# A change to a kernel

A Trainium2 kernel in raw Bass. Each change is traced through the code before it is run; then its result is given, and at the end why.

## The inputs

From the reference program:

~~~python
kernel_name = 'mk_xattn_ffn_d1_seqx_r4_1ec210'
~~~

The reference program's inputs, by name, type and shape:

~~~text
x: float32 [4, 512, 512]
ctx_512: float32 [4, 1601, 128]
L0_xattn_Wq: float32 [2048, 512]
L0_xattn_w_kc_q: float32 [16, 128, 384]
L0_xattn_w_kc_kv: float32 [16, 128, 128]
L0_xattn_W_qr: float32 [16, 384, 64]
L0_xattn_W_kr: float32 [16, 128, 64]
L0_xattn_Wo: float32 [512, 2048]
L0_ffn_router_w: float32 [512, 8]
L0_ffn_router_b: float32 [8]
L0_ffn_expert_w: float32 [8, 512, 512]
L0_ffn_expert_b: float32 [8, 512]
L0_ffn_proj_w: float32 [512, 512]
L0_ffn_proj_b: float32 [512]
L0_ffn_norm_w: float32 [512]
~~~

## The kernel

This version passes the check below. Parts that the changes do not touch are left out, as marked.

~~~python
from contextlib import ExitStack
import numpy as np
import concourse.bass as bass
from concourse import mybir
F32 = mybir.dt.float32
F32R = mybir.dt.float32r
U32 = mybir.dt.uint32
ACT = mybir.ActivationFunctionType
ALU = mybir.AluOpType
AX = mybir.AxisListType
P = 128
B, S, D = 4, 512, 512
L, C = 1601, 128
H, K, CQ, R = 16, 128, 384, 64
E = 8
LT = (L + P - 1) // P
LR = L - (LT - 1) * P
ST = S // P
KD = D // P
QT = CQ // P
CH = 402
CHUNKS = [(c * CH, min(CH, L + 1 - c * CH), min(CH, L - c * CH)) for c in range(4)]
GROUPS = [range(4 * g, min(4 * g + 4, LT)) for g in range(4)]
HW = S // 2
NT = B * ST
LN_EPS, RMS_EPS = 1e-5, 1e-6
# ... lines 27 to 32 stand in the diff
    def has(self, d):
        return self.h is None or 0 <= self.h + d < H
def heads_of(eng, b, step, first=True, last=True):
    n0 = b * H
    for h in (0, 1):
        step(Place(h, n0 + h, h % 2, stored=None if first else b))
    with eng.Fori(1, H // 2 - 1) as i:
        for p in (0, 1):
            step(Place(None, n0 + i * 2 + p, p))
    for h in range(H - 2, H + 1):
        step(Place(h, n0 + h, h % 2, next_batch=None if last else b + 1))
def batches(eng, step):
    step(0, True, False)
    with eng.Fori(1, B - 1) as b:
        step(b, False, False)
    step(B - 1, False, True)
def pairs(eng, step):
    for p in (0, 1):
        step(0, p, p, True)
    with eng.Fori(1, H // 2) as i:
        for p in (0, 1):
            step(i, p, i * 2 + p, False)
def build(nc, x, kv, w_first, w_fold, w_score, router_w, router_b, expert_w, expert_b, proj_w,
          proj_b, norm_w, rope_q, rope_k, iota, out):
    with ExitStack() as ctx:
        sem = lambda name: ctx.enter_context(nc.semaphore(name))
        x1_dram = nc.dram_tensor("x1_scratch", (P, NT, D), F32).ap()
        fold_g = nc.dram_tensor("g_scratch", (H, P, CQ), F32).ap()
        fold_o = nc.dram_tensor("wo_scratch", (H, P, D), F32).ap()
        folds_stored = sem("folds_stored")
        x1_stored = sem("x1_stored")
# ... lines 64 to 74 stand in the diff
    score_in = [sb(f"score_in{p}", [R, CQ + C]) for p in (0, 1)]
    fold_out = [sb(f"fold_out{p}", [P, CQ + D]) for p in (0, 1)]
    bank = [mem.enter_context(nc.psum_tensor(f"fold_ps{i}", [P, 512], F32)) for i in range(4)]
    loaded, made_g, made_o = [sem("fold_loaded0"), sem("fold_loaded1")], sem("made_g"), sem("made_o")
    copied_g, copied_o = sem("copied_g"), sem("copied_o")
    with nc.Block() as block:
        @block.sync
        def _(sp):
            def step(i, p, n, first):
                if p == 0 and not first:
                    sp.wait_ge(made_o, i * 2)
                sp.dma_start(fold_in[p][:], w_fold[bass.ds(n, 1)].rearrange("a p n -> (a p) n")).then_inc(loaded[p], 16)
                sp.dma_start(score_in[p][:], w_score[bass.ds(n, 1)].rearrange("a p n -> (a p) n")).then_inc(loaded[p], 16)
            pairs(sp, step)
        @block.tensor
        def _(pe):
            def step(i, p, n, first):
# ... lines 92 to 95 left out
                for m in range(QT):
                    mm = nc.tensor.matmul(bank[2 * p][:, m * P:(m + 1) * P], score_in[p][:, m * P:(m + 1) * P],
                                          score_in[p][:, CQ:CQ + C], start=True, stop=True)
                mm.then_inc(made_g, 1)
                nc.tensor.matmul(bank[2 * p + 1][:], fold_in[p][:, 0:C], fold_in[p][:, C:C + D],
# ... lines 101 to 103 left out
        def _(dve):
            def step(i, p, n, first):
# ... lines 106 to 108 left out
                nc.vector.tensor_copy(fold_out[p][:, 0:CQ], bank[2 * p][:, 0:CQ]).then_inc(copied_g, 1)
            pairs(dve, step)
        @block.scalar
        def _(act):
            def step(i, p, n, first):
# ... lines 114 to 116 left out
                nc.scalar.activation(fold_out[p][:, CQ:CQ + D], bank[2 * p + 1][:], ACT.Copy).then_inc(copied_o, 1)
                act.wait_ge(copied_o, n + 1)
                act.wait_ge(copied_g, n + 1)
                act.dma_start(fold_g[bass.ds(n, 1)].rearrange("a p n -> (a p) n"), fold_out[p][:, 0:CQ]).then_inc(folds_stored, 16)
# ... lines 121 to 153 stand in the diff
    sums = sb("sums", [P, 2, ST, 4])
    rsum = sb("rsum", [P, 1])
    recip = sb("recip", [P, 2, ST])
    stats = sb("stats", [P, ST, 6])
    mv = sb("mv", [P, ST, 2])
    var = sb("var", [P, ST])
    std = sb("std", [P, ST])
    rstd = sb("rstd", [P, ST])
    with ExitStack() as shared:
        sh = lambda name, shape: shared.enter_context(nc.sbuf_tensor(name, shape, F32))
        kv_r, kv_t = sh("kv_r", [P, LT, C]), sh("kv_t", [P, LT, C])
    eT = [pair(f"eT{f}", [P, LT, HW]) for f in (0, 1)]
    psum = lambda name, shape: mem.enter_context(nc.psum_tensor(name, shape, F32))
    score_bank = psum("score_bank", [P, 4, 512])
    turn_bank = [psum(f"turn_bank{i}", [P, 4, P]) for i in (0, 1)]
    ctx_bank = psum("ctx_bank", [P, S])
    item_bank = psum("item_bank", [P, 512])
    tables_in, kv_loaded, x_in = sem("tables_in"), sem("kv_loaded"), sem("x_in")
    rotary_in = sem("rotary_in")
    wq_loaded, wr_loaded, wo_loaded = sem("wq_loaded"), sem("wr_loaded"), sem("wo_loaded")
    ident_zero, ident_ready, pad_ready = sem("ident_zero"), sem("ident_ready"), sem("pad_ready")
    stat_made, var_ready, eps_added, std_ready, rstd_ready, xn_ready = (sem("stat_made"), sem("var_ready"),
        sem("eps_added"), sem("std_ready"), sem("rstd_ready"), sem("xn_ready"))
    kv_mult, kv_roped, kv_hi, kv_lo = sem("kv_mult"), sem("kv_roped"), sem("kv_hi"), sem("kv_lo")
    pro_turned, pro_hi, pro_lo = sem("pro_turned"), sem("pro_hi"), sem("pro_lo")
    wq_hi, wq_lo, wo_hi, wo_lo = sem("wq_hi"), sem("wq_lo"), sem("wo_hi"), sem("wo_lo")
    wr_hi, wr_lo = sem("wr_hi"), sem("wr_lo")
    scores_ready, max_part, nmax_ready = sem("scores_ready"), sem("max_part"), sem("nmax_ready")
    exp_done, sum_done, recip_done = sem("exp_done"), sem("sum_done"), sem("recip_done")
    e_turned, e_hi, e_lo = sem("e_turned"), sem("e_hi"), sem("e_lo")
    pv_done, ctx_hi, ctx_lo = sem("pv_done"), sem("ctx_hi"), sem("ctx_lo")
    qa_ready, qa_hi, qa_lo = sem("qa_ready"), sem("qa_hi"), sem("qa_lo")
    qb_ready, rope_mult, rope_sum = sem("qb_ready"), sem("rope_mult"), sem("rope_sum")
    rope_hi, rope_lo = sem("rope_hi"), sem("rope_lo")
    qc_ready, qc_hi, qc_lo = sem("qc_ready"), sem("qc_hi"), sem("qc_lo")
    op_ready, op_done = sem("op_ready"), sem("op_done")
    f32 = lambda ap: ap.bitcast(F32)
    with nc.Block() as block:
        @block.sync
        def _(sp):
            one = lambda t, h: t[bass.ds(h, 1)].rearrange("a p n -> (a p) n")
            def load_inputs(b, first):
                if not first:
                    sp.wait_ge(op_done, b * 64 - 60)
                sp.dma_start(x_next[:], x[bass.ds(b, 1)].rearrange("a (t p) d -> p (a t) d", p=P)).then_inc(x_in, 16)
                if first:
                    sp.dma_start(trig_k[:], rope_k).then_inc(rotary_in, 16)
                sp.wait_ge(pad_ready, b + 1)
                kv_b = kv[bass.ds(b, 1)]
                sp.dma_start(kv_in[:, 0:LT - 1, :], kv_b[:, 0:(LT - 1) * P].rearrange("a (t p) c -> p (a t) c", p=P)).then_inc(kv_loaded, 16)
                sp.dma_start(kv_in[0:LR, LT - 1, :], kv_b[:, (LT - 1) * P:L].rearrange("a p c -> (a p) c")).then_inc(kv_loaded, 16)
            def load_weights(b, first, last):
                def load_query(h, free):
                    if free is not None:
                        sp.wait_ge(wq_lo, free)
                    sp.dma_start(wq_in[:], one(w_first, h)[:, 0:D]).then_inc(wq_loaded, 16)
                def load_rotary(h, free):
                    if free is not None:
                        sp.wait_ge(wr_lo, free)
                    sp.dma_start(wr_in[:, 0:CQ], one(w_first, h)[:, D:WQ]).then_inc(wr_loaded, 16)
                    sp.dma_start(wr_in[:, CQ:2 * CQ], one(fold_g, h)).then_inc(wr_loaded, 16)
                def load_out(h, free):
                    if free is not None:
                        sp.wait_ge(wo_lo, free)
                    sp.dma_start(wo_in[:], one(fold_o, h)).then_inc(wo_loaded, 16)
                n0 = b * H
# ... lines 220 to 227 left out
                with sp.Fori(2, H - 2) as h:
# ... lines 229 to 231 left out
                load_rotary(H - 1, n0 + H - 1)
                load_out(H - 3, n0 + H - 3)
                load_out(H - 2, n0 + H - 2)
                if not last:
                    load_inputs(b + 1, False)
                load_out(H - 1, n0 + H - 1)
            load_inputs(0, True)
            sp.dma_start(cos_q[:], rope_q[0]).then_inc(tables_in, 16)
# ... lines 240 to 245 stand in the diff
            pool.wait_ge(ident_zero, 1)
            nc.gpsimd.affine_select(out=ident[:], in_=ident[:], compare_op=ALU.not_equal, fill=1.0, base=0,
                                    pattern=[[-1, P]], channel_multiplier=1).then_inc(ident_ready, 1)
            def low(out, full, high):
                return nc.gpsimd.tensor_tensor(out, full, f32(high), ALU.subtract)
            def first_low(n):
                pool.wait_ge(wq_hi, n + 1)
                low(wq[1][:], wq_in[:], wq[0][:]).then_inc(wq_lo, 1)
            def rotary_low(n):
                pool.wait_ge(wr_hi, n + 1)
                low(wr[1][:], wr_in[:], wr[0][:]).then_inc(wr_lo, 1)
            def rope(n, m):
                pool.wait_ge(rope_mult, n * 3 + max(2, m + 1))
                nc.gpsimd.tensor_tensor(straight[:, m, :], straight[:, m, :], turned_q[:, m, :], ALU.add).then_inc(rope_sum, 1)
            def rope_low(n, m):
                pool.wait_ge(rope_hi, n * 3 + (m + 1))
                low(qr[1][:, m, :], straight[:, m, :], qr[0][:, m, :]).then_inc(rope_lo, 1)
            def head(at):
# ... lines 264 to 266 left out
                if at.has(-1):
                    pool.wait_ge(wo_hi, n)
                    low(wo[1][:], wo_in[:], wo[0][:]).then_inc(wo_lo, 1)
                if at.has(2):
                    first_low(n + 2)
                if at.has(1):
                    rope(n + 1, 0)
                    rope(n + 1, 1)
                    rope_low(n + 1, 0)
                    rope_low(n + 1, 1)
                    rope(n + 1, 2)
                    rope_low(n + 1, 2)
            def batch(b, first, last):
                n0 = b * H
# ... lines 281 to 286 stand in the diff
        def _(pe):
            def split_product(out, w, xx, first, last):
                nc.tensor.matmul(out, w[0], xx[0], start=first, stop=False)
                nc.tensor.matmul(out, w[0], xx[1], start=False, stop=False)
                return nc.tensor.matmul(out, w[1], xx[0], start=False, stop=last)
            def chain_a(n, part):
                if part[0] == 0:
                    pe.wait_ge(wq_lo, n + 1)
                for k in part:
                    w = [t[:, k * P:(k + 1) * P] for t in wq]
                    mm = split_product(item_bank[:], w, [t[:, k, :] for t in xnT], k == 0, k == KD - 1)
                if part[-1] == KD - 1:
# ... lines 299 to 307 left out
            def chain_c(n):
                pe.wait_ge(rope_mult, n * 3 + 3)
                for m in range(QT):
                    if m != 1:
                        pe.wait_ge(rope_lo, n * 3 + max(2, m + 1))
                    w = [t[:, CQ + m * P:CQ + (m + 1) * P] for t in wr]
                    mm = split_product(item_bank[:], w, [t[:, m, :] for t in qr], m == 0, m == QT - 1)
                mm.then_inc(qc_ready, 1)
            def scores(at, t, c):
                lo, width, _ = CHUNKS[c]
                if t == 0 and c == 0:
                    pe.wait_ge(qc_lo, at.n + 1)
                if t > 0 or at.h != 0:
                    pe.wait_ge(exp_done, at.n * 16 + (4 * t + c - 3))
                q = [w[:, t * P:(t + 1) * P] for w in qc[at.p]]
                split_product(score_bank[:, c, 0:width], q, [k[:, lo:lo + width] for k in kvT], True, True).then_inc(scores_ready, 1)
            def turn(n, h, t, g, added=None):
                if g < 3:
                    last_key = min((GROUPS[g][-1] + 1) * P, L)
# ... lines 327 to 329 left out
                if added is not None:
                    pe.wait_ge(op_done, added)
                for i, lt in enumerate(GROUPS[g]):
                    rows = min(P, L - lt * P)
                    mm = nc.tensor.transpose(turn_bank[g % 2][0:rows, i, :], e32[t % 2][:, lt * P:lt * P + rows], ident[:])
                mm.then_inc(e_turned, 1)
            def context(n, half, part, first=False):
# ... lines 337 to 342 left out
                for lt in range(LT):
                    rows = min(P, L - lt * P)
                    mm = nc.tensor.matmul(out, kvl[kp][0:rows, lt, :], eT[half][ep][0:rows, lt, :],
                                          start=(part == 0 and lt == 0), stop=(part == 2 and lt == LT - 1))
                if part == 2:
                    mm.then_inc(pv_done, 1)
            def project(at, j):
# ... lines 350 to 359 left out
                split_product(out, [t[:, j * P:(j + 1) * P] for t in ctxT], [t[:] for t in wo], True, True).then_inc(op_ready, 1)
            def outputs_before(n, t, bank, any_before):
                before, heads = (t - 1, 1) if t > 0 else (ST - 1, 2)
                those = [j for j in range(ST) if OUT_STAGE[j] == before and j % 2 == bank]
                return n * 4 + (those[-1] + 1 - heads * 4) if those and any_before else None
            def head(at):
                n = at.n
                for t in range(ST):
                    for c in range(4):
# ... lines 369 to 372 left out
                        if t == 0 and at.has(-1):
                            turn(n - 1, None, ST - 1, c, outputs_before(n, 0, c, at.has(-2)))
                    if t == 0:
                        if at.has(-1):
                            context(n - 1, 0, 2)
                        if at.has(1):
                            chain_a(n + 1, range(0, KD))
# ... lines 380 to 405 left out
            def turn_inputs(b, first, g):
# ... lines 407 to 414 left out
                else:
                    if g == 4:
                        pe.wait_ge(kv_roped, b * 2 + 2)
                    for i, lt in enumerate(GROUPS[g - 4]):
                        mm = nc.tensor.transpose(turn_bank[g % 2][:, i, :], kv_r[:, lt, :], ident[:])
                mm.then_inc(pro_turned, 1)
            def batch(b, first, last):
                n0 = b * H
# ... lines 423 to 425 left out
                chain_a(n0, range(KD))
# ... lines 427 to 436 left out
        def _(act):
            def hi(out, in_):
                return nc.scalar.activation(out, in_, ACT.Copy)
            def chain_hi(n, m):
                act.wait_ge(rope_sum, n * 3 + (m + 1))
                hi(qr[0][:, m, :], straight[:, m, :]).then_inc(rope_hi, 1)
            def turn_hi(n, h, t, g):
# ... lines 444 to 448 left out
                hi(eT[half][0][0:rows, 4 * g:4 * g + k, (t % 2) * P:(t % 2 + 1) * P], turn_bank[g % 2][0:rows, 0:k, :]).then_inc(e_hi, 1)
            def query_weights_hi(n, first=False):
# ... lines 451 to 453 left out
                hi(wq[0][:], wq_in[:]).then_inc(wq_hi, 1)
            def rotary_weights_hi(n, first=False):
# ... lines 456 to 458 left out
                hi(wr[0][:], wr_in[:]).then_inc(wr_hi, 1)
            def context_hi(n, half):
                act.wait_ge(pv_done, n * 2 + (half + 1))
                cols = slice(half * HW, (half + 1) * HW)
                hi(ctxT[0][:, cols], ctx_bank[:, cols]).then_inc(ctx_hi, 1)
            def head(at):
                n = at.n
                for t in range(ST):
                    if t == 2 and at.has(-1):
                        context_hi(n - 1, 1)
                    for g in range(4):
                        if t > 0 and at.has(0):
                            turn_hi(n, at.h, t - 1, g)
                        if t == 0 and at.has(-1):
                            turn_hi(n - 1, None, ST - 1, g)
# ... lines 474 to 482 left out
                    if t == 0 and at.h == H and at.next_batch is not None:
                        norm_root(at.next_batch)
                    if t == 3 and at.has(1):
                        act.wait_ge(qc_ready, n + 2)
                        hi(qc[1 - at.p][0][:], item_bank[:]).then_inc(qc_hi, 1)
                    if at.has(0):
                        act.wait_ge(nmax_ready, n * 4 + (t + 1))
                        for c, (lo, _, width) in enumerate(CHUNKS):
                            nc.scalar.activation(e32[t % 2][:, lo:lo + width], score_bank[:, c, 0:width], ACT.Exp,
                                                 bias=nmax[:, at.p, t:t + 1],
                                                 accum_out=sums[:, at.p, t, c:c + 1]).then_inc(exp_done, 1)
                    if t == 0 and at.has(1):
                        act.wait_ge(qa_ready, n + 2)
                        hi(qk[0][:], item_bank[:]).then_inc(qa_hi, 1)
                    if t == 1 and at.has(-1):
# ... lines 498 to 500 left out
                        hi(wo[0][:], wo_in[:]).then_inc(wo_hi, 1)
# ... lines 502 to 506 left out
            def inputs_hi(b, g):
                act.wait_ge(pro_turned, b * 8 + (g + 1))
                if g < 4:
                    hi(xnT[0][:, :, g * P:(g + 1) * P], turn_bank[g % 2][:]).then_inc(pro_hi, 1)
                else:
                    k = len(GROUPS[g - 4])
                    lo = GROUPS[g - 4][0] * P
                    hi(kvT[0][:, lo:lo + k * P], turn_bank[g % 2][:, 0:k, :].rearrange("p k c -> p (k c)")).then_inc(pro_hi, 1)
            def batch(b, first, last):
                n0 = b * H
                query_weights_hi(n0, first)
                rotary_weights_hi(n0, first)
                if not first:
                    act.wait_ge(op_done, n0 * 4)
                    act.dma_start(x1_dram[:, bass.ds(b * ST - ST, ST), :], x1[:]).then_inc(x1_stored, 16)
                act.wait_ge(kv_mult, b * 3 + 3)
                for g in range(4):
                    inputs_hi(b, g)
                act.wait_ge(qa_ready, n0 + 1)
                hi(qk[0][:], item_bank[:]).then_inc(qa_hi, 1)
# ... lines 527 to 535 stand in the diff
                act.wait_ge(qc_ready, n0 + 1)
                hi(qc[0][0][:], item_bank[:]).then_inc(qc_hi, 1)
                act.wait_ge(kv_lo, b + 1)
                heads_of(act, b, head, first, last)
            norm_root(0)
            batches(act, batch)
            act.wait_ge(op_done, B * H * 4)
            act.dma_start(x1_dram[:, B * ST - ST:B * ST, :], x1[:]).then_inc(x1_stored, 16)
        @block.vector
        def _(dve):
            def low(out, full, high):
                return nc.vector.tensor_tensor(out, full, f32(high), ALU.subtract)
            def chain_rope(n, m, first=False):
                dve.wait_ge(qb_ready, n * 3 + (m + 1))
                if m == 0 and not first:
                    dve.wait_ge(rope_lo, n * 3)
                nc.vector.tensor_tensor(straight[:, m, :], item_bank[:], cos_q[:, m, :], ALU.mult)
# ... lines 553 to 557 left out
            def turn_lo(n, t, g):
# ... lines 559 to 562 left out
                low(eT[half][1][0:rows, 4 * g:4 * g + k, cols], turn_bank[g % 2][0:rows, 0:k, :],
# ... lines 564 to 569 left out
            def context_lo(n, half):
                dve.wait_ge(ctx_hi, n * 2 + (half + 1))
                cols = slice(half * HW, (half + 1) * HW)
                low(ctxT[1][:, cols], ctx_bank[:, cols], ctxT[0][:, cols]).then_inc(ctx_lo, 1)
            def add_output(n, p, j, first):
# ... lines 575 to 578 left out
                so_far = x_next if first else x1
                nc.vector.scalar_tensor_tensor(x1[:, j, :], out, recip[:, p, j:j + 1], so_far[:, j, :],
                                               ALU.mult, ALU.add).then_inc(op_done, 1)
            def norm_stats(b):
                dve.wait_ge(x_in, b * 16 + 16)
                for t in range(ST):
# ... lines 585 to 587 left out
                for t in range(ST):
# ... lines 589 to 591 left out
            def norm(b, t):
# ... lines 593 to 598 left out
                nc.vector.tensor_scalar(xn[t % 2][:], x_next[:, t, :], mv[:, t, 0:1], rstd[:, t:t + 1],
                                        ALU.subtract, ALU.mult).then_inc(xn_ready, 1)
            two = lambda ap: ap.rearrange("p t (f two) -> p t f two", two=2)
            hc, fc = C // 2, C // 4
            def trig(which, lo, hi):
                return trig_k[:, which, :, lo:hi].rearrange("p t (f o) -> p t f o", o=1).broadcast_to([P, LT, hi - lo, 2])
            def rope_keys_products(b, first):
                dve.wait_ge(kv_loaded, b * 32 + 32)
                if not first:
                    dve.wait_ge(pv_done, b * 2 * H - 1)
                nc.vector.tensor_tensor(two(kv_t[:, :, 0:hc]), two(kv_in[:, :, hc:C]), trig(1, 0, fc), ALU.mult).then_inc(kv_mult, 1)
                nc.vector.tensor_tensor(two(kv_t[:, :, hc:C]), two(kv_in[:, :, 0:hc]), trig(1, fc, hc), ALU.mult).then_inc(kv_mult, 1)
                nc.vector.tensor_tensor(two(kv_r[:]), two(kv_in[:]), trig(0, 0, hc), ALU.mult).then_inc(kv_mult, 1)
            def rope_keys_sums(b):
                dve.wait_ge(kv_mult, b * 3 + 3)
                nc.vector.tensor_tensor(kv_r[:, :, 0:hc], kv_r[:, :, 0:hc], kv_t[:, :, 0:hc], ALU.subtract).then_inc(kv_roped, 1)
                nc.vector.tensor_tensor(kv_r[:, :, hc:C], kv_r[:, :, hc:C], kv_t[:, :, hc:C], ALU.add).then_inc(kv_roped, 1)
            def head(at):
                n = at.n
                for t in range(ST):
                    if t == 2 and at.has(-1):
                        context_lo(n - 1, 1)
                    for c, (_, _, width) in enumerate(CHUNKS):
# ... lines 622 to 626 left out
                        if t == 0 and at.has(-1):
                            turn_lo(n - 1, ST - 1, c)
# ... lines 629 to 633 left out
                    if t == 0 and at.has(-1):
                        reciprocal(n - 1, 1 - at.p, ST - 1)
                    if t == 0:
                        if at.has(-1):
                            context_lo(n - 1, 0)
                        if at.has(1):
                            dve.wait_ge(qa_hi, n + 2)
                            low(qk[1][:], item_bank[:], qk[0][:]).then_inc(qa_lo, 1)
# ... lines 642 to 645 left out
                    if t == 2:
                        if at.has(1):
                            chain_rope(n + 1, 2)
                        if at.has(-1):
                            if at.h == 1 and at.stored is not None:
                                dve.wait_ge(x1_stored, at.stored * 16)
                            add_output(n - 1, 1 - at.p, 0, at.h == 1)
                            add_output(n - 1, 1 - at.p, 1, at.h == 1)
                    if t == 0 and at.h == H and at.next_batch is not None:
                        norm(at.next_batch, 0)
                        norm(at.next_batch, 1)
                        rope_keys_products(at.next_batch, False)
                    if t == 3:
                        if at.has(1):
                            dve.wait_ge(qc_hi, n + 2)
                            low(qc[1 - at.p][1][:], item_bank[:], qc[1 - at.p][0][:]).then_inc(qc_lo, 1)
                        if at.has(-1):
                            add_output(n - 1, 1 - at.p, 2, at.h == 1)
                            add_output(n - 1, 1 - at.p, 3, at.h == 1)
                    if t == 0 and at.h == H - 1 and at.next_batch is not None:
                        dve.wait_ge(qa_ready, n + 1)
# ... lines 667 to 674 stand in the diff
                dve.wait_ge(pro_hi, b * 8 + (g + 1))
                if g < 4:
                    low(xnT[1][:, :, g * P:(g + 1) * P], turn_bank[g % 2][:], xnT[0][:, :, g * P:(g + 1) * P]).then_inc(pro_lo, 1)
                else:
                    k = len(GROUPS[g - 4])
                    lo = GROUPS[g - 4][0] * P
                    low(kvT[1][:, lo:lo + k * P], turn_bank[g % 2][:, 0:k, :].rearrange("p k c -> p (k c)"),
                        kvT[0][:, lo:lo + k * P]).then_inc(pro_lo, 1)
# ... lines 683 to 697 stand in the diff
                low(qk[1][:], item_bank[:], qk[0][:]).then_inc(qa_lo, 1)
                inputs_low(b, 4)
                chain_rope(n0, 0, True)
                inputs_low(b, 5)
                chain_rope(n0, 1, True)
# ... lines 703 to 714 stand in the diff
                low(kvl[1][:], kv_r[:], kvl[0][:]).then_inc(kv_lo, 1)
                heads_of(dve, b, head, first, last)
            dve.wait_ge(ident_ready, 1)
            pad_keys()
            norm_stats(0)
            norm(0, 0)
# ... lines 721 to 741 stand in the diff
    small = sb("small", [P, 64])
    col = lambda i, n=1: small[:, i:i + n]
    stats, mv, var, std, rstd = col(0, 6), col(6, 2), col(8), col(9), col(10)
    ss, ms, rms, rrms = col(11), col(12), col(13), col(14)
    diff, ratio, den, w1, w2, idxf = col(15), col(16), col(17), col(18), col(19), col(20, 2)
    logits, top, hot1, hot2 = col(24, 8), col(32, 8), col(40, 8), col(48, 8)
    idx = sb("idx", [P, 8], U32)
    full_w = [sb(f"full_w{p}", [P, E]) for p in (0, 1)]
    psum = lambda name, shape: mem.enter_context(nc.psum_tensor(name, shape, F32))
# ... lines 751 to 790 stand in the diff
        def _(pool):
            nc.gpsimd.memset(ident[:], 0.0).then_inc(s["id_zero"], 1)
# ... lines 793 to 799 stand in the diff
            def store(n):
                pool.wait_ge(s["fin_ready"], n + 1)
                pool.wait_ge(s["res_in"], n * 16 + 16)
                nc.gpsimd.tensor_tensor(y[:], y[:], x_res[:], ALU.add).then_inc(s["out_ready"], 1)
# ... lines 804 to 806 left out
            nc.gpsimd.tensor_tensor(z_res[0][:], z[:], pb[:], ALU.add).then_inc(s["res_ready"], 1)
            pool.dma_start(x_res[:], x1_rows[:, 0, :]).then_inc(s["res_in"], 16)
            pool.wait_ge(s["z_ready"], 2)
            nc.gpsimd.tensor_tensor(z_res[1][:], z[:], pb[:], ALU.add).then_inc(s["res_ready"], 1)
            with pool.Fori(0, NT // 2 - 1) as i:
                for p in (0, 1):
                    n = i * 2 + p
                    store(n)
                    pool.dma_start(x_res[:], one(x1_rows, n + 1)).then_inc(s["res_in"], 16)
                    pool.wait_ge(s["z_ready"], n + 3)
                    nc.gpsimd.tensor_tensor(z_res[p][:], z[:], pb[:], ALU.add).then_inc(s["res_ready"], 1)
            store(NT - 2)
            pool.dma_start(x_res[:], x1_rows[:, NT - 1, :]).then_inc(s["res_in"], 16)
# ... lines 820 to 822 left out
        def _(pe):
# ... lines 824 to 827 left out
            def turn(bank, src, done):
                for k in range(KD):
                    mm = nc.tensor.transpose(bank[:, k, :], src[:, k * P:(k + 1) * P], ident[:])
                mm.then_inc(done, 1)
            def over_width(bank, w, x_of, done):
                for k in range(KD):
                    mm = split_product(bank, [t[:, k, :] for t in w], x_of(k), k == 0, k == KD - 1)
# ... lines 835 to 838 left out
            def route(n, p):
                pe.wait_ge(s["z_lo"], n + 1)
                over_width(router_bank[:, 0:E], zT[p], lambda k: [t[:, k, :] for t in rw], s["routed"])
            def tile(at):
                n, p = at.n, at.p
# ... lines 844 to 850 stand in the diff
                    if e == 2 and at.has(-1):
                        pe.wait_ge(s["comb_step"], n * E)
                        turn(comb_bank, comb[1 - p], s["comb_turned"])
                    if e == 3 and at.has(1):
# ... lines 855 to 861 stand in the diff
                        route(n + 1, 1 - p)
            pe.wait_ge(s["id_ready"], 1)
            turn_z(0)
            pe.wait_ge(s["rw_lo"], 1)
# ... lines 866 to 868 left out
        def _(act):
            def hi(out_ap, in_):
                return nc.scalar.activation(out_ap, in_, ACT.Copy)
# ... lines 872 to 874 left out
            def z_high(n, p):
                act.wait_ge(s["z_turned"], n + 1)
                hi(zT[p][0][:], z_bank[:]).then_inc(s["z_hi"], 1)
# ... lines 878 to 880 left out
            def tile(at):
                n, p = at.n, at.p
                for e in range(E):
# ... lines 884 to 889 stand in the diff
                    if e == 4 and at.has(1):
                        z_high(n + 1, 1 - p)
                    if e == 5 and at.has(-1):
# ... lines 893 to 895 left out
                        ratio_of(n + 1)
                    if e == 6 and at.has(-1):
                        act.wait_ge(s["ms_ready"], n)
# ... lines 899 to 921 stand in the diff
                nc.vector.bn_aggr(mv, stats).then_inc(s["z_mv"], 1)
                dve.wait_ge(s["z_mv"], n + 1)
                nc.vector.tensor_scalar(var, small[:, 7:8], LN_EPS, None, ALU.add).then_inc(s["z_var"], 1)
            def z_norm(n):
# ... lines 926 to 929 left out
                dve.wait_ge(s["res_ready"], n)
                nc.vector.tensor_scalar(z[:], x_norm[:], small[:, 6:7], rstd, ALU.subtract, ALU.mult).then_inc(s["z_ready"], 1)
            def z_low(n, p):
                dve.wait_ge(s["z_hi"], n + 1)
                low(zT[p][1][:], z_bank[:], zT[p][0][:]).then_inc(s["z_lo"], 1)
            def pick(n):
# ... lines 936 to 939 left out
                step(0, nc.vector.tensor_tensor(logits, router_bank[:, 0:E], rb[:], ALU.add))
# ... lines 941 to 945 left out
                nc.vector.tensor_scalar(hot1, lane[:], small[:, 20:21], None, ALU.is_equal)
                step(4, nc.vector.tensor_scalar(hot2, lane[:], small[:, 21:22], None, ALU.is_equal))
# ... lines 948 to 957 left out
            def combine(at, e):
                n, p = at.n, at.p
                dve.wait_ge(s["act_done"], n * E + (e + 1))
# ... lines 961 to 964 left out
                else:
                    dve.wait_ge(s["comb_step"], n * E + e)
                    nc.vector.scalar_tensor_tensor(comb[p][:], hid[e % 2][:], w, comb[p][:], ALU.mult, ALU.add).then_inc(s["comb_step"], 1)
            def tile(at):
                n, p = at.n, at.p
                for e in range(E):
                    if at.has(0):
                        dve.wait_ge(s["hid_ready"], n * E + (e + 1))
                        if at.h != 0 or e >= 2:
                            dve.wait_ge(s["comb_step"], n * E + (e - 1))
# ... lines 975 to 980 stand in the diff
                        dve.wait_ge(s["comb_hi"], n)
                        low(combT[1][:], comb_bank[:], combT[0][:]).then_inc(s["comb_lo"], 1)
                    if e == 4 and at.has(1):
                        z_low(n + 1, 1 - p)
                    if e == 5 and at.has(-1):
                        dve.wait_ge(s["projected"], n)
                        dve.wait_ge(s["res_ready"], n)
# ... lines 988 to 990 left out
                    if e == 6 and at.has(-1):
                        dve.wait_ge(s["squared"], n)
                        nc.vector.tensor_scalar(ms, ss, 1.0 / D, RMS_EPS, ALU.mult, ALU.add).then_inc(s["ms_ready"], 1)
# ... lines 994 to 999 left out
                    if e == 7 and at.has(-1):
                        dve.wait_ge(s["rms_ready"], n)
                        nc.vector.reciprocal(rrms, rms).then_inc(s["rrms_ready"], 1)
                        dve.wait_ge(s["rrms_ready"], n)
# ... lines 1004 to 1021 stand in the diff
    f = np.arange(length, dtype=np.float32)[:, None] * inv[None, :].astype(np.float32)
    return np.repeat(np.sin(f), 2, axis=-1), np.repeat(np.cos(f), 2, axis=-1)
def _layout(inputs):
    a = {k: np.asarray(v) for k, v in inputs.items()}
    order = np.r_[0:128, 192:320, 128:192, 320:384]
    wq = a["L0_xattn_Wq"].reshape(H, K, KD, P).transpose(0, 3, 2, 1).reshape(H, P, D)
    w_first = np.concatenate([wq, a["L0_xattn_w_kc_q"][:, :, order]], axis=2)
    wo = a["L0_xattn_Wo"].reshape(D, H, K).transpose(1, 2, 0)
    w_fold = np.concatenate([a["L0_xattn_w_kc_kv"], wo], axis=2)
    w_score = np.concatenate([a["L0_xattn_W_qr"][:, order, :].transpose(0, 2, 1),
                              a["L0_xattn_W_kr"].transpose(0, 2, 1)], axis=2)
    sin, cos = _rope(S, CQ)
    pack = lambda t: t.T.reshape(QT, P, S).transpose(1, 0, 2)
# ... lines 1035 to 1037 left out
    sin, cos = _rope(L, C)
    pad = lambda t: np.concatenate([t, np.zeros((LT * P - L, C // 2), np.float32)]).reshape(LT, P, C // 2).transpose(1, 0, 2)
    rope_k = np.stack([pad(cos[:, ::2]), pad(sin[:, ::2])], axis=1)
    ew = a["L0_ffn_expert_w"].reshape(E, KD, P, D).transpose(0, 2, 1, 3)
    pw = a["L0_ffn_proj_w"].reshape(KD, P, D).transpose(1, 0, 2)
    rw = a["L0_ffn_router_w"].reshape(KD, P, E).transpose(1, 0, 2)
    iota = np.broadcast_to(np.arange(E, dtype=np.float32), (P, E))
    return {"x": a["x"], "kv": a["ctx_512"], "w_first": w_first, "w_fold": w_fold, "w_score": w_score,
            "router_w": rw, "router_b": a["L0_ffn_router_b"], "expert_w": ew, "expert_b": a["L0_ffn_expert_b"],
            "proj_w": pw, "proj_b": a["L0_ffn_proj_b"], "norm_w": a["L0_ffn_norm_w"],
            "rope_q": rope_q.astype(np.float32), "rope_k": rope_k.astype(np.float32), "iota": iota}
def kernel(**inputs):
# ... lines 1050 to 1052 left out
    arrays = {f"in_{k}": np.ascontiguousarray(v) for k, v in _layout(inputs).items()}
    args = [nc.dram_tensor(k, v.shape, mybir.dt.from_np(v.dtype), kind="ExternalInput").ap()
            for k, v in arrays.items()]
    args.append(nc.dram_tensor("out_dram", (B, S, D), F32, kind="ExternalOutput").ap())
    build(nc, *args)
    return _run(nc, [arrays], core_ids=[0]).results[0]["out_dram"]
~~~

## The check

Each version is built for the chip and then run in the instruction-level simulator with its race detector on. The run must end, and the outputs must be finite and agree with the reference within bounds. A version can fail by a data race, a semaphore race, a deadlock, NaN or inf, wrong values, a read of memory that it has not written, or a refusal by the build. The simulator fills memory that was never written with NaN and refuses most reads of bytes that still belong to an earlier tile.

## Change 1, to the kernel above

~~~diff
--- before.py
+++ after.py
@@ -27,6 +27,8 @@
 WQ = D + CQ
 OUT_STAGE = (2, 2, 3, 3)
 AK = 2
+EARLY = {"ew": [P, E * KD, D], "eb": [P, E, D], "pb": [P, D], "nw": [P, D], "x_norm": [P, D],
+         "rw_in": [P, KD, E], "rb": [P, E], "lane": [P, E]}
 class Place:
     def __init__(self, h, n, p, stored=None, next_batch=None):
         self.h, self.n, self.p, self.stored, self.next_batch = h, n, p, stored, next_batch
@@ -64,11 +66,23 @@
         with ExitStack() as mem:
             fold_weights(nc, mem, sem, w_fold, w_score, fold_g, fold_o, folds_stored)
         with ExitStack() as mem:
+            early = {name: mem.enter_context(nc.sbuf_tensor("early_" + name, shape, F32))
+                     for name, shape in EARLY.items()}
+        everyone = lambda v: v.rearrange("(a n) -> a n", a=1).broadcast_to([P, v.shape[0]])
+        expert_inputs = [(early["x_norm"][:], x1_dram[:, 0, :]), (early["rw_in"][:], router_w),
+                         (early["lane"][:], iota), (early["rb"][:], everyone(router_b)),
+                         (early["pb"][:], everyone(proj_b)), (early["nw"][:], everyone(norm_w))]
+        for e in range(E):
+            expert_inputs.append((early["ew"][:, e * KD:(e + 1) * KD, :], expert_w[e]))
+            expert_inputs.append((early["eb"][:, e, :], everyone(expert_b[e])))
+        experts_in = sem("experts_in")
+        with ExitStack() as mem:
             attention(nc, mem, sem, x, kv, w_first, fold_g, fold_o, rope_q, rope_k, folds_stored,
-                      x1_dram, x1_stored)
+                      x1_dram, x1_stored, expert_inputs, experts_in)
         with ExitStack() as mem:
-            experts(nc, mem, sem, x1_dram, x1_stored, router_w, router_b, expert_w, expert_b,
-                    proj_w, proj_b, norm_w, iota, out)
+            kept = [mem.enter_context(nc.sbuf_tensor("kept_" + name, shape, F32R if name == "ew" else F32))
+                    for name, shape in EARLY.items()]
+            experts(nc, mem, sem, x1_dram, x1_stored, early, kept[0], experts_in, proj_w, out)
 def fold_weights(nc, mem, sem, w_fold, w_score, fold_g, fold_o, folds_stored):
     sb = lambda name, shape, dt=F32: mem.enter_context(nc.sbuf_tensor(name, shape, dt))
     fold_in = [sb(f"fold_in{p}", [P, C + D]) for p in (0, 1)]
@@ -121,33 +135,33 @@
                 act.dma_start(fold_o[bass.ds(n, 1)].rearrange("a p n -> (a p) n"), fold_out[p][:, CQ:CQ + D]).then_inc(folds_stored, 16)
             pairs(act, step)
 def attention(nc, mem, sem, x, kv, w_first, fold_g, fold_o, rope_q, rope_k, folds_stored, x1_dram,
-              x1_stored):
+              x1_stored, expert_inputs, experts_in):
     sb = lambda name, shape, dt=F32: mem.enter_context(nc.sbuf_tensor(name, shape, dt))
     pair = lambda name, shape: (sb(name + "_hi", shape, F32R), sb(name + "_lo", shape, F32R))
-    kvT = pair("kvT", [P, LT * P])
-    kvl = pair("kvl", [P, LT, C])
     with ExitStack() as shared:
         kv_in = shared.enter_context(nc.sbuf_tensor("kv_in", [P, LT, C], F32))
     xnT = pair("xnT", [P, KD, S])
     wq = pair("wq", [P, D])
     wr = pair("wr", [P, 2 * CQ])
-    wo = pair("wo", [P, D])
     qk = pair("qk", [P, S])
     qr = pair("qr", [P, QT, S])
-    qc = [pair(f"qc{p}", [P, S]) for p in (0, 1)]
-    ctxT = pair("ctxT", [P, S])
-    e32 = [sb(f"e32_{p}", [P, L + 1]) for p in (0, 1)]
-    x1 = sb("x1", [P, ST, D])
-    xn = [sb(f"xn{p}", [P, D]) for p in (0, 1)]
-    wq_in = sb("wq_in", [P, D])
-    wr_in = sb("wr_in", [P, 2 * CQ])
-    wo_in = sb("wo_in", [P, D])
     x_next = sb("x_next", [P, ST, D])
     trig_k = sb("trig_k", [P, 2, LT, C // 2])
     cos_q = sb("cos_q", [P, QT, S])
     sin_q = sb("sin_q", [P, QT, S])
     straight = sb("straight", [P, QT, S])
     turned_q = sb("turned_q", [P, QT, S])
+    xn = [sb(f"xn{p}", [P, D]) for p in (0, 1)]
+    wq_in = sb("wq_in", [P, D])
+    wr_in = sb("wr_in", [P, 2 * CQ])
+    kvT = pair("kvT", [P, LT * P])
+    kvl = pair("kvl", [P, LT, C])
+    wo = pair("wo", [P, D])
+    qc = [pair(f"qc{p}", [P, S]) for p in (0, 1)]
+    ctxT = pair("ctxT", [P, S])
+    e32 = [sb(f"e32_{p}", [P, L + 1]) for p in (0, 1)]
+    x1 = sb("x1", [P, ST, D])
+    wo_in = sb("wo_in", [P, D])
     ident = sb("ident", [P, P])
     mx = sb("mx", [P, 4])
     nmax = sb("nmax", [P, 2, ST])
@@ -240,6 +254,9 @@
             sp.dma_start(sin_q[:], rope_q[1]).then_inc(tables_in, 16)
             sp.wait_ge(folds_stored, 32 * H)
             batches(sp, load_weights)
+            sp.wait_ge(qc_lo, B * H)
+            for place, src in expert_inputs:
+                sp.dma_start(place, src).then_inc(experts_in, 16)
         @block.gpsimd
         def _(pool):
             nc.gpsimd.memset(ident[:], 0.0).then_inc(ident_zero, 1)
@@ -281,6 +298,8 @@
                 first_low(n0)
                 rotary_low(n0)
                 first_low(n0 + 1)
+                rope_low(n0, 0)
+                rope_low(n0, 1)
                 heads_of(pool, b, head)
             batches(pool, batch)
         @block.tensor
@@ -527,9 +546,9 @@
                 query_weights_hi(n0 + 1)
                 inputs_hi(b, 4)
                 inputs_hi(b, 5)
+                inputs_hi(b, 6)
                 chain_hi(n0, 0)
                 chain_hi(n0, 1)
-                inputs_hi(b, 6)
                 inputs_hi(b, 7)
                 chain_hi(n0, 2)
                 hi(kvl[0][:], kv_r[:]).then_inc(kv_hi, 1)
@@ -667,8 +686,6 @@
                         pad_keys()
                     if t == 3 and at.h == H - 1 and at.next_batch is not None:
                         norm_stats(at.next_batch)
-                    if t == 3 and at.h == H and at.next_batch is not None:
-                        rope_keys_sums(at.next_batch)
             def pad_keys():
                 nc.vector.tensor_tensor(kv_in[:, LT - 1, :], ident[:], ident[:], ALU.subtract).then_inc(pad_ready, 1)
             def inputs_low(b, g):
@@ -683,15 +700,13 @@
             def first_rope(n, m):
                 dve.wait_ge(rope_mult, n * 3 + max(2, m + 1))
                 nc.vector.tensor_tensor(straight[:, m, :], straight[:, m, :], turned_q[:, m, :], ALU.add).then_inc(rope_sum, 1)
-            def first_rope_low(n, m):
-                dve.wait_ge(rope_hi, n * 3 + (m + 1))
-                low(qr[1][:, m, :], straight[:, m, :], qr[0][:, m, :]).then_inc(rope_lo, 1)
             def batch(b, first, last):
                 n0 = b * H
                 for g in range(4):
                     inputs_low(b, g)
                     if g < 2:
                         norm(b, g + 2)
+                rope_keys_sums(b)
                 if first:
                     dve.wait_ge(tables_in, 32)
                 dve.wait_ge(qa_hi, n0 + 1)
@@ -703,12 +718,12 @@
                 first_rope(n0, 0)
                 first_rope(n0, 1)
                 inputs_low(b, 6)
-                first_rope_low(n0, 0)
                 chain_rope(n0, 2, True)
                 first_rope(n0, 2)
-                first_rope_low(n0, 1)
                 inputs_low(b, 7)
-                first_rope_low(n0, 2)
+                dve.wait_ge(rope_hi, n0 * 3 + 3)
+                dve.wait_ge(rope_lo, n0 * 3 + 2)
+                low(qr[1][:, 2, :], straight[:, 2, :], qr[0][:, 2, :]).then_inc(rope_lo, 1)
                 dve.wait_ge(qc_hi, n0 + 1)
                 low(qc[0][1][:], item_bank[:], qc[0][0][:]).then_inc(qc_lo, 1)
                 dve.wait_ge(kv_hi, b + 1)
@@ -721,21 +736,23 @@
             norm(0, 1)
             dve.wait_ge(rotary_in, 16)
             rope_keys_products(0, True)
-            rope_keys_sums(0)
             batches(dve, batch)
-def experts(nc, mem, sem, x1_dram, x1_stored, router_w, router_b, expert_w, expert_b, proj_w, proj_b,
-            norm_w, iota, out):
+def experts(nc, mem, sem, x1_dram, x1_stored, early, ew_lo, experts_in, proj_w, out):
     sb = lambda name, shape, dt=F32: mem.enter_context(nc.sbuf_tensor(name, shape, dt))
     pair = lambda name, shape: (sb(name + "_hi", shape, F32R), sb(name + "_lo", shape, F32R))
-    ew = pair("ew", [P, E * KD, D])
-    pw = pair("pw", [P, KD, D])
+    ew = (sb("ew_hi", [P, E * KD, D], F32R), ew_lo)
+    with ExitStack() as whole:
+        pw_in = whole.enter_context(nc.sbuf_tensor("pw_in", [P, KD, D], F32))
+    pw_lo = sb("pw_lo", [P, KD, D], F32R)
+    pw = (sb("pw_hi", [P, KD, D], F32R), pw_lo)
+    whole_weights = lambda e: pw_in[:] if e == E else early["ew"][:, e * KD:(e + 1) * KD, :]
+    split_weights = lambda e: tuple(w[:] for w in pw) if e == E else tuple(w[:, e * KD:(e + 1) * KD, :] for w in ew)
     rw = pair("rw", [P, KD, E])
     zT = [pair(f"zT{p}", [P, KD, P]) for p in (0, 1)]
     combT = pair("combT", [P, KD, P])
-    stage = [sb(f"stage{i}", [P, 2, D]) for i in (0, 1)]
-    eb, pb, nw, rb = sb("eb", [P, E, D]), sb("pb", [P, D]), sb("nw", [P, D]), sb("rb", [P, E])
-    rw_in, lane, ident = sb("rw_in", [P, KD, E]), sb("lane", [P, E]), sb("ident2", [P, P])
-    x_norm, x_res, z, y = sb("x_norm", [P, D]), sb("x_res", [P, D]), sb("z", [P, D]), sb("y", [P, D])
+    eb, pb, nw, rb, rw_in, lane, x_norm = (early[name] for name in ("eb", "pb", "nw", "rb", "rw_in", "lane", "x_norm"))
+    ident = sb("ident2", [P, P])
+    x_res, z, y = sb("x_res", [P, D]), sb("z", [P, D]), sb("y", [P, D])
     hid = [sb(f"hid{i}", [P, D]) for i in (0, 1)]
     z_res = [sb(f"z_res{p}", [P, D]) for p in (0, 1)]
     comb = [sb(f"comb{p}", [P, D]) for p in (0, 1)]
@@ -751,40 +768,23 @@
     hid_bank = [psum(f"hid_bank{i}", [P, D]) for i in range(4)]
     comb_bank, z_bank = psum("comb_bank", [P, KD, P]), psum("z_bank", [P, KD, P])
     proj_bank, router_bank = psum("proj_bank", [P, D]), psum("router_bank", [P, D])
-    names = """small_in stage_in0 stage_in1 w_hi w_lo rw_hi rw_lo xn_in res_in res_ready id_zero id_ready
+    names = """pw_in w_hi w_lo rw_hi rw_lo xn_in res_in res_ready id_zero id_ready
         z_stat z_mv z_var z_std z_rstd z_ready z_turned z_hi z_lo routed route_step diff_ready ratio_ready
         weights_ready hid_ready hid_added act_done comb_step comb_turned comb_hi comb_lo projected
         y_ready squared ms_ready rms_ready rrms_ready fin_ready out_ready out_stored""".split()
     s = {name: sem("x_" + name) for name in names}
-    PIECES = E * KD // 2 + KD // 2
-    piece = lambda t: (ew, t) if t < E * KD // 2 else (pw, t - E * KD // 2)
-    tile_of = lambda n: (n // ST, n % ST)
+    EARLY_DMAS = 16 * (6 + 2 * E)
     f32 = lambda ap: ap.bitcast(F32)
     with nc.Block() as block:
         @block.sync
         def _(sp):
-            everyone = lambda v: v.rearrange("(a n) -> a n", a=1).broadcast_to([P, v.shape[0]])
-            sp.dma_start(rw_in[:], router_w).then_inc(s["small_in"], 16)
-            sp.dma_start(lane[:], iota).then_inc(s["small_in"], 16)
-            sp.dma_start(rb[:], everyone(router_b)).then_inc(s["small_in"], 16)
-            sp.dma_start(pb[:], everyone(proj_b)).then_inc(s["small_in"], 16)
-            sp.dma_start(nw[:], everyone(norm_w)).then_inc(s["small_in"], 16)
-            for e in range(E):
-                sp.dma_start(eb[:, e, :], everyone(expert_b[e])).then_inc(s["small_in"], 16)
             x1_rows = x1_dram
+            sp.dma_start(pw_in[:], proj_w).then_inc(s["pw_in"], 16)
             sp.wait_ge(x1_stored, 16 * B)
-            sp.dma_start(x_norm[:], x1_rows[:, 0, :]).then_inc(s["xn_in"], 16)
             def load_norm(n):
                 sp.wait_ge(s["z_ready"], n)
                 sp.dma_start(x_norm[:], x1_rows[:, bass.ds(n, 1)].rearrange("p a d -> p (a d)")).then_inc(s["xn_in"], 16)
-            for t in range(PIECES):
-                if t == 2:
-                    load_norm(1)
-                if t >= 2:
-                    sp.wait_ge(s["w_lo"], t - 1)
-                src = expert_w[t // 2, :, (t % 2) * 2:(t % 2) * 2 + 2, :] if t < E * KD // 2 else \
-                    proj_w[:, (t - E * KD // 2) * 2:(t - E * KD // 2) * 2 + 2, :]
-                sp.dma_start(stage[t % 2][:], src).then_inc(s[f"stage_in{t % 2}"], 16)
+            load_norm(1)
             with sp.Fori(2, NT) as n:
                 load_norm(n)
         @block.gpsimd
@@ -793,7 +793,7 @@
             pool.wait_ge(s["id_zero"], 1)
             nc.gpsimd.affine_select(out=ident[:], in_=ident[:], compare_op=ALU.not_equal, fill=1.0, base=0,
                                     pattern=[[-1, P]], channel_multiplier=1).then_inc(s["id_ready"], 1)
-            pool.wait_ge(s["small_in"], 16 * (5 + E))
+            pool.wait_ge(experts_in, EARLY_DMAS)
             x1_rows = x1_dram
             out_rows = out.rearrange("b s d -> (b s) d").rearrange("(n p) d -> p n d", p=P)
             one = lambda v, n: v[:, bass.ds(n, 1)].rearrange("p a d -> p (a d)")
@@ -844,7 +844,7 @@
                 for e in range(E):
                     if at.has(0):
                         if at.h == 0:
-                            pe.wait_ge(s["w_lo"], 2 * e + 2)
+                            pe.wait_ge(s["w_lo"], e + 1)
                         if at.h != 0 or e >= 4:
                             pe.wait_ge(s["hid_added"], n * E + (e - 3))
                         over_width(hid_bank[e % 4][:], zT[p], lambda k: [t[:, e * KD + k, :] for t in ew], s["hid_ready"])
@@ -855,7 +855,7 @@
                         turn_z(n + 1)
                     if e == 4 and at.has(-1):
                         if at.h == 1:
-                            pe.wait_ge(s["w_lo"], PIECES)
+                            pe.wait_ge(s["w_lo"], E + 1)
                         pe.wait_ge(s["comb_lo"], n)
                         over_width(proj_bank[:], combT, lambda k: [t[:, k, :] for t in pw], s["projected"])
                     if e == 5 and at.has(1):
@@ -884,6 +884,8 @@
                     if at.has(0):
                         act.wait_ge(s["hid_added"], n * E + (e + 1))
                         nc.scalar.activation(hid[e % 2][:], hid[e % 2][:], ACT.Silu).then_inc(s["act_done"], 1)
+                        if at.h == 0 and e + 3 <= E:
+                            weights_high(e + 3)
                     if e == 2 and at.has(-1):
                         act.wait_ge(s["comb_turned"], n)
                         hi(combT[0][:], comb_bank[:]).then_inc(s["comb_hi"], 1)
@@ -899,23 +901,29 @@
                         nc.scalar.activation(rms, ms, ACT.Sqrt).then_inc(s["rms_ready"], 1)
                     if e == 6 and at.has(2):
                         z_root(n + 2)
-            act.wait_ge(s["small_in"], 16 * (5 + E))
+            def weights_high(e):
+                if e == 0:
+                    act.wait_ge(experts_in, EARLY_DMAS)
+                if e == E:
+                    act.wait_ge(s["pw_in"], 16)
+                hi(split_weights(e)[0], whole_weights(e)).then_inc(s["w_hi"], 1)
+            act.wait_ge(experts_in, EARLY_DMAS)
             hi(rw[0][:], rw_in[:]).then_inc(s["rw_hi"], 1)
             z_root(0)
             z_high(0, 0)
+            weights_high(0)
+            weights_high(1)
             z_root(1)
             ratio_of(0)
-            for t in range(PIECES):
-                w, r = piece(t)
-                act.wait_ge(s[f"stage_in{t % 2}"], 16 * (t // 2 + 1))
-                hi(w[0][:, 2 * r:2 * r + 2, :], stage[t % 2][:]).then_inc(s["w_hi"], 1)
+            weights_high(2)
             heads_of(act, 0, tile)
         @block.vector
         def _(dve):
             def low(out_ap, full, high):
                 return nc.vector.tensor_tensor(out_ap, full, f32(high), ALU.subtract)
             def z_stats(n):
-                dve.wait_ge(s["xn_in"], n * 16 + 16)
+                if not (isinstance(n, int) and n == 0):
+                    dve.wait_ge(s["xn_in"], n * 16)
                 nc.vector.bn_stats(stats, x_norm[:]).then_inc(s["z_stat"], 1)
                 dve.wait_ge(s["z_stat"], n + 1)
                 nc.vector.memset(col(56), 0.0)
@@ -975,6 +983,8 @@
                         nc.vector.tensor_tensor(hid[e % 2][:], hid_bank[e % 4][:], eb[:, e, :], ALU.add).then_inc(s["hid_added"], 1)
                         if e >= 1:
                             combine(at, e - 1)
+                        if at.h == 0 and e + 2 <= E:
+                            weights_low(e + 2)
                     if e == 2 and at.has(1):
                         z_norm(n + 1)
                     if e == 2 and at.has(-1):
@@ -1004,18 +1014,19 @@
                         nc.vector.scalar_tensor_tensor(y[:], y[:], rrms, nw[:], ALU.mult, ALU.mult).then_inc(s["fin_ready"], 1)
                 if at.has(0):
                     combine(at, E - 1)
+            def weights_low(e):
+                dve.wait_ge(s["w_hi"], e + 1)
+                low(split_weights(e)[1], whole_weights(e), split_weights(e)[0]).then_inc(s["w_lo"], 1)
             dve.wait_ge(s["rw_hi"], 1)
             low(rw[1][:], rw_in[:], rw[0][:]).then_inc(s["rw_lo"], 1)
             z_stats(0)
             z_norm(0)
             z_low(0, 0)
+            weights_low(0)
             z_stats(1)
             pick(0)
             weigh(0, 0)
-            for t in range(PIECES):
-                w, r = piece(t)
-                dve.wait_ge(s["w_hi"], t + 1)
-                low(w[1][:, 2 * r:2 * r + 2, :], stage[t % 2][:], w[0][:, 2 * r:2 * r + 2, :]).then_inc(s["w_lo"], 1)
+            weights_low(1)
             heads_of(dve, 0, tile)
 def _rope(length, dim):
     inv = np.float32(1.0) / np.float32(10000.0) ** (np.arange(0, dim, 2, dtype=np.float32) / np.float32(dim))
~~~

### Trace

1. Hunks in order.
 - `EARLY`: eight shapes.
 - `build`: `early` tensors allocated and released, `expert_inputs` (22 DMAs), `experts_in`, and `kept` over the same base.
 - Attention buffers reordered.
 - SP tail: wait `qc_lo`, then 22 loads.
 - Pool: `rope_low(n0,0/1)` in the batch prologue.
 - ACT: `inputs_hi(b,6)` ahead of `chain_hi` 0 and 1.
 - DVE: `rope_keys_sums` moved; two `first_rope_low` dropped, the third kept behind new waits.
 - Experts: `stage` removed, `ew_lo` over early `ew`, `pw_lo` over `pw_in`, new `w_hi`/`w_lo` counts, `xn_in` shifted by one, `small_in` replaced by `experts_in`.

2. Which bytes does `early` cover? ew 65536, eb 16384, pb, nw and x_norm 2048 each, rw_in 128, rb 32, lane 32: 88256 per partition. In attention, `kv_in` is released, so `xnT` starts at the base: xnT 16384, wq 20480, wr 26624, qk 30720, qr 43008, x_next 51200, trig_k 57856, cos_q 64000, sin_q 70144, straight 76288, turned_q 82432, xn 86528, wq_in 88576, wr_in 91648 (running ends). The early tail stops inside `wq_in`. `kvT` and everything live in the final heads sits above it.

3. Is any covered buffer used after `sp.wait_ge(qc_lo, B * H)`? The 64th increment comes from DVE at head 62, t = 3, after `qc_hi`, hence after `qc_ready` of head 63. `chain_c` has then read wr and qr, having waited `rope_mult` 192 and `rope_lo` 192. `rope_lo` closes Pool's reads of straight; `rope_hi` closes ACT's. `chain_a` waited `wq_lo` 64, so wq_in, wq and xnT are finished. `qb_ready` covers qk, and cos_q/sin_q are DVE reads earlier in its FIFO. x_next is last read by `add_output(..., at.h == 1)` in batch 3, far earlier. Refills of kv_in, x_next and wq_in are all issued earlier and consumed behind their load semaphores; in `head`, pad_keys and norm run only when `next_batch is not None`. No live access remains.

4. Does the early `x_norm` load read row 0 of `x1_dram` after it was stored? SP has no direct `x1_stored` wait there. But DVE runs `dve.wait_ge(x1_stored, at.stored * 16)` with stored = 3 at head 1 of batch 3, i.e. 48, before it can post `qc_lo` 64. Three stores of 16 must all have landed for 48. Row 0 belongs to batch 0, so it is ordered.

5. Rope prologue. `rope_lo` now has two writers. Pool increments to n0*3+1 and +2; DVE does `dve.wait_ge(rope_lo, n0 * 3 + 2)` before adding the third. The next Pool increment depends on `rope_mult` of head n0+1, whose `chain_rope` waits `rope_lo` at (n0+1)*3. PE's waits of n0*3+2 and +3 therefore each have one meaning. Pool's reads of straight 0 and 1 do not meet DVE's `chain_rope(n0, 2, True)`, which writes slice 2. Pool's writes of qr lo follow ACT's `rope_hi`, issued after ACT passed the previous head's `qc_ready`, so the old `chain_c` reads are over.

6. Can this prologue lock? ACT `inputs_hi(b,6)` needs pro_turned b*8+7, and turn_bank 0 is freed by DVE `inputs_low(b,4)`, ahead of the rope sums. ACT then does chain_hi 0 and 1 on rope_sum from `first_rope`, which DVE issues before `inputs_low(b,6)`. `inputs_low(b,7)` needs ACT's inputs_hi 7, which follows chain_hi 1. Then DVE waits rope_hi n0*3+3 and Pool's two lows. Pool's earlier `first_low(n0 + 1)` waits on `query_weights_hi(n0+1)`, which ACT issues before inputs_hi 4. The PE interleaving is left out, but moving inputs_hi 6 earlier adds no dependency on chain_hi, so no cycle appears.

7. `rope_keys_sums(b)` now runs after four `inputs_low`. It waits `kv_mult` b*3+3, and PE's g == 4 turn waits `kv_roped` b*2+2, so consumers still follow it. kv_r and kv_t lie over `eT0_hi`. Could someone write there in the longer interval? At h == H only t = 3, half 1, is turned, which is eT1; the new batch's eT0 writes come after ACT's `kv_lo` wait. The products started behind pv_done b*2*H-1, half 0 of the last head.

8. Experts space: 88256 + ew_hi 65536 + pw_lo 8192 + pw_hi 8192 + rw 256 + zT 8192 + combT 4096 + ident 512 + x_res/z/y 6144 + hid, z_res, comb 12288 + small 256 + idx 32 + full_w 64 = 202016. The Trainium skill's SBUF page gives about 208 KiB usable (212992), so over 10 KiB is free.

9. Who waits for the early data? 22 × 16 = 352 = `EARLY_DMAS`. ACT and Pool wait it themselves. DVE's first read follows `dve.wait_ge(s["rw_hi"], 1)`, posted by ACT after that wait; eb, lane, rb and x_norm are covered transitively. x_norm reloads: load 1 gives xn_in 16, load 15 gives 240; `z_stats(n)` waits n*16, and load n waits `z_ready` n, the last read of row n−1. Pool's x_res of row 0 is ordered by step 4; rows from 1 on follow `z_ready` 2, which follows SP's `x1_stored` 64.

10. Weight pipeline. ACT posts w_hi 1, 2, 3 before tile 0, then 4 to 9 at e = 0 to 5. DVE's low(0) and low(1) precede the tile; at e it waits w_hi e+3: at e = 0 that is 3 (already issued), at e = 3 it is 6 (ACT after silu 2), at e = 6 it is 9 (ACT after silu 5, behind pw_in). PE asks w_lo e+1: 1 and 2 up front, 8 from DVE's e = 5, and 9 at tile 1. z_root(1) needs DVE's z_stats(1), behind low(0) on w_hi 1, which ACT already posted. Every wait points backwards.

11. In-place split: `low` reads early ew, subtracts ew_hi and writes kept ew at the same address and width, elementwise; ACT's read is closed by w_hi. A partially shifted overlap would be the danger; here the offsets are equal. pw_in/pw_lo follow the same rule. Both DVE inputs start at partition 0, so no quadrant hazard; Pool's new lows touch only SBUF, as required of that engine.

12. Weighing: no fault found on any schedule. The riskiest access is the early DMAs over attention buffers, closed by `sp.wait_ge(qc_lo, B * H)` together with the layout sum of step 2. The residual doubt lies in the left-out PE lines. The forecast is a pass.

Verdict before the run: it passes the check (chance of passing: 85 in 100).

### Result

The version failed with a data race.

~~~text
RaceCondition: Single-core race (core 0)
WRITE(pw_in) without proper synchronization with prior op READ(x1) that updates x1_stored to 64, but this WRITE only waited on x1_stored >= 48. Both are SDMA packets (numbered per (queue, engine) ring, over the whole run, in the order their producers registered them): prior is packets on HWDGE queue of Activation (qActDynamicHW) engines 0,1,2,3,4,5,6,7,8,9,10,11,12,13,14,15 (#35 on engine 0); current is packets on HWDGE queue of SP (qSPDynamicHW) engines 0,1,2,3,4,5,6,7,8,9,10,11,12,13,14,15 (#325 on engine 0): different DMA queues, and nothing but a waited semaphore orders packets across queu [cut]
Prior Instruction I-9300 : ACT DMACopy wait:S[op_done]>=256 out=[dt.float32@x1_scratch_set+6144:[[8192, 128], [1, 2048]]] in=[dt.float32@x1_set:[[2048, 128], [1, 2048]]] queue=qActDynamicHW mode=Copy oob_is_err=True cce_op=AluOpType.bypass single_packet=False ant_dge_precooked=True  update:S[x1_stored]+=16
Current Instruction I-12457 :  SP DMACopy out=[dt.float32@pw_in_set:[[2048, 128], [1, 2048]]] in=[dt.float32@in_proj_w_set:[[2048, 128], [1, 2048]]] queue=qSPDynamicHW mode=Copy oob_is_err=True cce_op=AluOpType.bypass single_packet=False ant_dge_precooked=True  update:S[x_pw_in]+=16
~~~

## Trying a fix

The message sets the last `x1` store, whose completion takes `x1_stored` to 64, against SP's load of `pw_in`, which is ordered only behind 48. In the reordered attention layout `wr_in` ends at byte 91648; kvT, kvl, wo, qc, ctxT and e32 take 55872 up to `x1`, which covers 147520 to 155712. In the experts layout 88256 kept bytes and 65536 of `ew_hi` put `pw_in` at 153792 to 161984. The two share 1920 bytes. The added line `sp.dma_start(pw_in[:], proj_w)` stands before `sp.wait_ge(x1_stored, 16 * B)`, so it can write them while ACT's store still reads. A repair must put that wait before the load. Swapping the two lines does this and keeps the layout. `ew_hi` also meets `x1`, in expert 7, but ACT writes it at e = 4, after `hid_added`, which follows DVE's wait for `load_norm(1)`, already behind 64.

~~~diff
--- before.py
+++ after.py
@@ -780,6 +780,6 @@
         def _(sp):
             x1_rows = x1_dram
+            sp.wait_ge(x1_stored, 16 * B)
             sp.dma_start(pw_in[:], proj_w).then_inc(s["pw_in"], 16)
-            sp.wait_ge(x1_stored, 16 * B)
             def load_norm(n):
                 sp.wait_ge(s["z_ready"], n)
~~~

With the wait first, all four stores of `x1` have finished reading before `pw_in` is written. ACT's last store needs only `op_done`, so SP's wait can be met. No count or address changes: `pw_in` still reaches 16 and its only consumer waits for that. The remaining risk is a second fault in the experts part, which the stopped run may not have reached, such as the in-place split or a wait in a left-out line. The forecast is a pass. Chance of passing: 87 in 100.

The patched version passed the check.

The run confirms that waiting for 64 before the `pw_in` load removes the race, and that no second fault in the experts part stops the check; the patched version was not run on a chip. The patch cures the fault. It gives up only the overlap of that load with the last `x1` store. "its only consumer waits for that" is false: DVE's `low` also reads `pw_in`, ordered through `w_hi`. "A repair must put that wait before the load" is too strict: a layout that starts `pw_in` at byte 155712 or above, clear of `x1`, would also remove this overlap (not run).

## Why change 1 failed

The rule that decides is in the message and in the Trainium skill's DMA page alike: only a waited completion semaphore orders a DMA on ACT's queue and one on SP's. A chip is exposed too: `proj_w` could replace bytes the store has yet to read (not run).

The kernel before the change was protected twice. It loaded `stage` only after the wait for all the stores. The loads it issued above that wait began at `eb`, byte 168192, clear of its `x1` at 98880 to 107072.

The trace in hindsight. Step 8 laid out the experts tensors, then used the total only for "over 10 KiB is free". Step 2 stopped the overlap check at the end of `early` with "`kvT` and everything live in the final heads sits above it", so neither step compared `pw_in` with the attention buffers above 91648. Step 11 looked at `pw_in` only as an in-place pair ("follow the same rule").

The unchecked assumption is that leaving the attention block finished its DMAs. Step 4 had even found 48 as the value that SP's order rests on, and step 9 used 64 only for the rows of `x1_dram`, not for the `x1` buffer that the last store reads. Carrying step 2's running ends on to `x1` would have shown the overlap.

Step 12 was wrong to call the early DMAs the riskiest access and to place the residual doubt in the left-out PE lines: the fault lies in printed SP and ACT lines. The row ordering in step 9 holds, and the sums in steps 2 and 8 recount correctly.

To carry over. When a change reorders buffers or hoists a DMA load above a completion wait, add up the address of the load's destination in the old phase's layout, and check that any DMA that may still be reading or writing those bytes has its full completion count waited before the load.
